# A change to a kernel

A Trainium2 kernel in raw Bass. Each change is traced through the code before it is run; then its result is given, and at the end why.

## The inputs

From the reference program:

~~~python
kernel_name = 'mk_gps_d1_gnn_r8_794c06'
~~~

The reference program's inputs, by name, type and shape:

~~~text
x: float32 [6250, 256]
src: int32 [100000]
dst: int32 [100000]
edge_attr_16: float32 [100000, 16]
edge_attr_4: float32 [100000, 4]
L0_gnn_W_n: float32 [256, 256]
L0_gnn_attn_l: float32 [8, 32, 4]
L0_gnn_attn_r: float32 [8, 32, 4]
L0_gnn_attn_m: float32 [8, 16, 4]
L0_mix_w_qkv: float32 [1536, 256]
L0_mix_w_out: float32 [256, 512]
L0_mix_b_out: float32 [256]
L0_ffn_router_w: float32 [8, 256]
L0_ffn_w1: float32 [8, 682, 256]
L0_ffn_w2: float32 [8, 256, 682]
L0_ffn_w3: float32 [8, 682, 256]
~~~

## The kernel

This version passes the check below. Parts that the changes do not touch are left out, as marked.

~~~python
from contextlib import ExitStack
import numpy as np
import concourse.bass as bass
from concourse import mybir
P = 128
F32 = mybir.dt.float32
I32 = mybir.dt.int32
ALU = mybir.AluOpType
ACT = mybir.ActivationFunctionType
AX = mybir.AxisListType
ds = bass.ds
NODES, DIM = 6250, 256
EDGES, EPRO, TYPES = 100000, 16, 4
GHEADS, GDIM = 8, 32
MHEADS, MDIM = 8, 64
INNER = MHEADS * MDIM
# ... lines 17 to 20 left out
NT = 2 * -(-NODES // (2 * P))
NP = NT * P
KC = DIM // P
ET = 7
GROUP = ET * P
NG = 4 * -(-EDGES // (4 * GROUP))
# ... lines 27 to 29 left out
NWIN = NT - 1
HT = GHEADS * TYPES
ROW = DIM + HT
AGG = DIM + GHEADS
HC = 6
HW = -(-HID // HC)
HP = HC * HW
SENT = DIM + 2
BLK = 2 * P
CAP = NP + BLK
NBLK = 2 * -(-((2 * NODES + EXPERTS * (BLK - 1)) // BLK) // 2)
TRASH = float(1 << 20)
def build(nc, x, src, dst, dst_first, dst_last, dst_head, dst_tail, dst_before, dst_after, dst_cols, mask, epro,
          w_n, w_nT, attn_lr, attn_m, w_kvT, w_q, w_oT, b_out, router, w1T, w3T, w2T, out):
    xnT_d = nc.dram_tensor("xn_transposed", [NT, P, KC * P], F32).ap()
    table = nc.dram_tensor("node_table", [NP, ROW], F32).ap()
    er_table = nc.dram_tensor("right_scores", [NP, HT], F32).ap()
    pens_d = nc.dram_tensor("chain_penalties", [NG + 2, 4 * P], F32).ap()
    agg_d = nc.dram_tensor("aggregate", [2 * NP, AGG], F32)
    with ExitStack() as ctx:
        ident = ctx.enter_context(nc.sbuf_tensor("ident", [P, P], F32))
        iota_row = ctx.enter_context(nc.sbuf_tensor("iota_row", [P, P], F32))
        iota_col = ctx.enter_context(nc.sbuf_tensor("iota_col", [P, 1], F32))
        zeros = ctx.enter_context(nc.sbuf_tensor("zeros", [P, 512], F32))
# ... lines 54 to 69 stand in the diff
def tools(nc, ctx, tag):
    def sb(name, shape, dt=F32):
        return ctx.enter_context(nc.sbuf_tensor(f"{tag}_{name}", shape, dt))
    def ps(name):
        return ctx.enter_context(nc.psum_tensor(f"{tag}_{name}", [P, 512], F32))
    taken = []
    ctx.callback(lambda: (nc.clear_and_free_semaphores(taken), nc.all_engine_barrier()))
    def sem(name):
        taken.append(nc.alloc_semaphore(f"{tag}_{name}"))
        return taken[-1]
    passed = sem("passed")
    def hold(eng):
        eng.sem_inc(passed, 1)
    def sems(name, n=2):
        return [sem(f"{name}{j}") for j in range(n)]
    return sb, ps, sem, sems, hold
def constants(nc, ident, iota_row, iota_col, zeros, eps_col):
    with ExitStack() as ctx:
        sb, ps, sem, sems, hold = tools(nc, ctx, "const")
        row_i, col_i = sb("row_i", [P, P], I32), sb("col_i", [P, 1], I32)
        blank, counted = sem("blank"), sem("counted")
        block = ctx.enter_context(nc.Block())
        @block.gpsimd
        def _(pool):
            pool.memset(zeros[:, :], 0.0)
            pool.memset(eps_col[:, :], EPS)
            pool.memset(ident[:, :], 0.0).then_inc(blank, 1)
            pool.iota(row_i[:, :], [[1, P]], base=0, channel_multiplier=0).then_inc(counted, 1)
            pool.iota(col_i[:, :], [[1, 1]], base=0, channel_multiplier=1).then_inc(counted, 1)
            pool.wait_ge(blank, 1)
            pool.affine_select(out=ident[:, :], in_=ident[:, :], compare_op=ALU.not_equal, fill=1.0,
                               base=0, pattern=[[-1, P]], channel_multiplier=1)
        @block.vector
        def _(dve):
# ... lines 104 to 143 stand in the diff
                    pool.wait_ge(xT_ok[b], i + 1)
                    pool.dma_start(xnT_d[ds(t, 1), :, :].rearrange("o p n -> (o p) n"),
                                   xT[:, b, :, :].rearrange("p k n -> p (k n)")).then_inc(stored[b], 16)
                    pool.wait_ge(proj_ok[b], i + 1)
# ... lines 148 to 249 stand in the diff
            dve.tensor_scalar(wmean[:, :], wmean[:, :], 1.0 / MDIM, None, ALU.mult).then_inc(centre, 1)
# ... lines 251 to 274 stand in the diff
            pd = pdots[:, :].rearrange("p (q n) -> p q n", q=PAIRS)
            for h in range(2):
                s = slice(h * MDIM, (h + 1) * MDIM)
# ... lines 278 to 306 stand in the diff
                for q in range(PAIRS):
# ... lines 308 to 339 stand in the diff
          ident, iota_row, iota_col, zeros, table, er_table, pens_d, agg_d):
    GA = NG + 2
    H, TT = GHEADS, TYPES
    with ExitStack() as ctx:
        sb, ps, sem, sems, hold = tools(nc, ctx, "edge")
        src_all, dst_i, dstf = sb("src_all", [P, NG, ET], I32), sb("dst_i", [P, NG, ET], I32), sb("dstf", [P, NG, ET])
        mask_all = sb("mask_all", [P, NG, ET, TT])
        first_i, last_i = sb("first_i", [P, GA], I32), sb("last_i", [P, GA], I32)
        first_f, wcol, span, last_ind = sb("first_f", [P, GA]), sb("wcol", [P, GA]), sb("span", [P, GA]), sb("last_ind", [P, GA])
        rel = sb("rel", [P, NG, ET])
        widest_f, widest = sb("widest_f", [P, 1]), sb("widest", [P, 1], I32)
        pen_prev, pen_next, pen_head, pen_tail = (sb(n, [P, GA, ET]) for n in ("pprev", "pnext", "phead", "ptail"))
        chain_i, chain_f = sb("chain_i", [GA, 4, P], I32), sb("chain_f", [GA, 4, P])
        chain_eq, chain_pen = sb("chain_eq", [GA, 3, P]), sb("chain_pen", [GA, 4, P])
        e0 = sb("e0", [1, P])
        wneg, one, gap = sb("wneg", [P, GA]), sb("one", [P, 1]), sb("gap", [WINDOW, 2, GROUP])
        dstb, oht, oh = sb("dstb", [P, 2, GROUP], I32), sb("oht", [P, 2, GROUP]), sb("oh", [P, 2, ET, P])
        erw, pens = sb("erw", [P, 2, HT]), sb("pens", [H, 2, 4, P])
# ... lines 358 to 360 left out
        z, e, f1, b1, m, m2, q = (sb(n, [P, 2, w]) for n, w in (("z", ET * HT), ("e", H * ET), ("f1", H * ET), ("b1", H * ET),
# ... lines 362 to 364 left out
        fd, fac, cs = sb("fd", [1, 2, H]), sb("fac", [1, 2, H]), sb("cs", [1, 2, AGG])
        osum = sb("osum", [P, 2, AGG])
        pR, pA, pO, pC = [ps("R0"), ps("R1")], [ps("A0"), ps("A1")], [ps("O0"), ps("O1")], ps("C")
        pB = ps("B")
        indices_in, chain_in, small_in = sem("indices_in"), sem("chain_in"), sem("small_in")
        pre, chained, pens_stored = sem("pre"), sem("chained"), sem("pens_stored")
        ready = sem("ready")
        cols_in, feats_in, pens_in, oht_ok, oh_ok, r_done, z_ok, zm_ok, s_ok, e_ok, f_ok, b_ok, m_ok, tails_up = (
            sems(n) for n in ("cols_in", "feats_in", "pens_in", "oht", "oh", "r_done", "z", "zm", "s", "e", "f", "b", "m", "tails_up"))
        seed_ok, rscan_ok, lscan_ok, c_ok, d_ok, cd_up, uc_ok, ud_ok, m2_ok, m3_ok, q_ok, fd_ok, fac_ok, cs_ok = (
            sems(n) for n in ("seed", "rscan", "lscan", "c", "d", "cd_up", "uc", "ud", "m2", "m3", "q", "fd", "fac", "cs"))
        gap_ok = sems("gap")
        penx_ok, osum_ok, stored, carry_up = (sems(n) for n in ("penx", "osum", "stored", "carry_up"))
        idx_ok, gathered, p_ok, msg_ok, out_done = (sems(n, NBUF) for n in ("idx", "gathered", "p", "msg", "out_done"))
# ... lines 379 to 384 left out
        def wait_sums_of_two_before(eng, i, b):
            eng.wait_ge(out_done[(b + 2) % 4], i + b // 2)
        narrow = ExitStack()
        block = narrow.enter_context(nc.Block())
        @block.sync
        def _(sp):
            sp.dma_start(src_all[:, :, :], src).then_inc(indices_in, 16)
            sp.dma_start(dst_i[:, :, :], dst).then_inc(indices_in, 16)
            sp.dma_start(first_i[:, :], dst_first.to_broadcast([P, GA])).then_inc(indices_in, 16)
            sp.dma_start(last_i[:, :], dst_last.to_broadcast([P, GA])).then_inc(indices_in, 16)
# ... lines 395 to 402 left out
            def load(g, c, u):
                w = sp.value_load(dst_first[0:1, ds(g, 1)], min_val=0, max_val=NP - P)
                sp.wait_ge(oht_ok[c], u)
                hold(sp)
                sp.dma_start(dstb[:, c, :], dst_cols[ds(g, 1), :].to_broadcast([P, GROUP])).then_inc(cols_in[c], 16)
                sp.wait_ge(r_done[c], u)
                hold(sp)
                sp.dma_start(oht[WINDOW:P, c, :], epro[:, ds(g * GROUP, GROUP)]).then_inc(feats_in[c], 16)
                sp.dma_start(erw[0:WINDOW, c, :], er_table[ds(w, WINDOW), :]).then_inc(feats_in[c], 16)
                sp.wait_ge(c_ok[c], u)
                sp.wait_ge(d_ok[c], u)
                hold(sp)
                sp.dma_start(pens[:, c, :, :], pens_d[ds(g, 1), :].rearrange("g (k p) -> g k p", k=4)
                             .to_broadcast([H, 4, P])).then_inc(pens_in[c], 16)
            def store(g, c, u):
                w = sp.value_load(dst_first[0:1, ds(g, 1)], min_val=0, max_val=NP - P)
                sp.wait_ge(osum_ok[c], u + 1)
                hold(sp)
                sp.wait_ge(stored[1 - c], 16 * (u + c))
                hold(sp)
                sp.dma_start(agg_d[ds(w, P), :], osum[:, c, :]).then_inc(stored[c], 16)
            load(0, 0, 0)
            load(1, 1, 0)
            @turns(sp, NG // 4)
            def _(i):
                for b in range(4):
                    g, c, u = 4 * i + b, b % 2, 2 * i + b // 2
                    if not (is_first(i) and b < 2):
                        store(g - 2, c, u - 1)
                    load(g + 2, c, u + 1)
            for c in range(2):
                store(NG - 2 + c, c, NG // 2 - 1)
            for c in range(2):
                sp.wait_ge(stored[c], 16 * (NG // 2))
# ... lines 437 to 440 left out
        def _(pool):
            pool.wait_ge(indices_in, 64)
            @turns(pool, NG // 4)
            def _(i):
                for b in range(4):
                    g = 4 * i + b
                    pool.wait_ge(out_done[b], i)
                    pool.tensor_copy(idx[:, b, :], src_all[:, ds(g, 1), :].rearrange("p o t -> p (o t)")).then_inc(idx_ok[b], 1)
                    pool.wait_ge(idx_ok[b], i + 1)
                    hold(pool)
                    for t in range(ET):
                        pool.indirect_dma_start(G[:, b, t, :], None, table, bass.IndirectOffsetOnAxis(idx[:, b, t:t + 1], 0)
                                                ).then_inc(gathered[b], 16)
        @block.vector
        def _(dve):
# ... lines 456 to 465 left out
            then(dve.tensor_tensor(span[:, :], span[:, :], first_f[:, :], ALU.subtract))
            then(dve.tensor_reduce(widest_f[:, :], span[:, :], AX.X, ALU.max))
# ... lines 468 to 470 left out
            then(dve.tensor_scalar(wneg[:, :], wcol[:, :], -1.0, None, ALU.mult))
            then(dve.memset(one[:, :], 1.0))
            then(dve.tensor_tensor(rel[:, :, :], dstf[:, :, :], first_f[:, 0:NG].rearrange("p (g o) -> p g o", o=1)
                                   .to_broadcast([P, NG, ET]), ALU.subtract))
# ... lines 475 to 478 left out
            then(dve.tensor_tensor(pen_head[:, 0:NG, :], dstf[:, :, :], dstf[:, :, 0:1].to_broadcast([P, NG, ET]), ALU.is_equal))
# ... lines 480 to 496 left out
            def step(i, b, front, back):
# ... lines 498 to 502 left out
                if front:
                    dve.wait_ge(gathered[b], 16 * ET * (i + 1))
                    dve.wait_ge(r_done[c], u + 1)
                    dve.tensor_tensor(z[:, c, :].rearrange("p (t n) -> p t n", t=ET), G[:, b, :, DIM:ROW],
                                      pR[c][:, 0:ET * HT].rearrange("p (t n) -> p t n", t=ET), ALU.add).then_inc(z_ok[c], 1)
# ... lines 508 to 513 left out
                if front:
                    mk = mask_all[:, ds(g, 1), :, :].rearrange("p o t (h y) -> p (o t) h y", h=1).to_broadcast([P, ET, H, TT])
                    dve.wait_ge(z_ok[c], u + 1)
                    dve.tensor_tensor(z4, z4, mk, ALU.mult).then_inc(zm_ok[c], 1)
                if back:
                    dve.wait_ge(uc_ok[cp], up + 1)
                    dve.wait_ge(m_ok[cp], up + 1)
                    dve.tensor_tensor(m2[:, cp, :], m[:, cp, :], uc[:, cp, :], ALU.max).then_inc(m2_ok[cp], 1)
                if front:
                    dve.wait_ge(zm_ok[c], u + 1)
                    dve.tensor_reduce(e[:, c, :].rearrange("p (h t) -> p t h", h=H), z4, AX.X, ALU.add).then_inc(s_ok[c], 1)
# ... lines 525 to 528 left out
                if front:
                    dve.wait_ge(s_ok[c], u + 1)
                    dve.scalar_tensor_tensor(e[:, c, :], e[:, c, :], SLOPE, e[:, c, :], ALU.mult, ALU.max).then_inc(e_ok[c], 1)
                if back:
                    dve.wait_ge(m3_ok[cp], up + 1)
                    dve.tensor_tensor(q[:, cp, :], e[:, cp, :], m3[:, cp, :], ALU.subtract).then_inc(q_ok[cp], 1)
                    dve.tensor_tensor(fd[:, cp, :], pB[0:1, cp * 2 * H:cp * 2 * H + H], m_ht[4][0:1, :, 0], ALU.subtract).then_inc(fd_ok[cp], 1)
                if front:
# ... lines 537 to 541 left out
                    dve.tensor_tensor(m[:, c, :], f1[:, c, :], b1[:, c, :], ALU.max).then_inc(m_ok[c], 1)
                if back:
                    g4 = G[:, bp, :, 0:DIM].rearrange("p t (h d) -> p t h d", h=H)
                    dve.wait_ge(p_ok[bp], ip + 1)
                    dve.tensor_tensor(g4, g4, G[:, bp, :, DIM:AGG].rearrange("p t (h o) -> p t h o", o=1)
                                      .to_broadcast([P, ET, H, GDIM]), ALU.mult).then_inc(msg_ok[bp], 1)
# ... lines 548 to 569 left out
                if back:
# ... lines 571 to 574 left out
                    dve.tensor_tensor(cs[:, cp, 0:DIM].rearrange("p (h d) -> p h d", h=H), pC[0:1, 0:DIM].rearrange("p (h d) -> p h d", h=H),
                                      fac[:, cp, :].rearrange("p (h o) -> p h o", o=1).to_broadcast([1, H, GDIM]), ALU.mult).then_inc(cs_ok[cp], 1)
                    dve.tensor_tensor(cs[:, cp, DIM:AGG], pC[0:1, DIM:AGG], fac[:, cp, :], ALU.mult).then_inc(cs_ok[cp], 1)
            @turns(dve, NG // 4)
            def _(i):
                for b in range(4):
                    step(i, b, True, not (is_first(i) and b == 0))
            step(NG // 4, 0, False, True)
        @block.scalar
        def _(act):
            act.wait_ge(ready, 1)
            def one_hot_nodes(i, b):
                g, c, u = place(i, b)
                act.wait_ge(cols_in[c], 16 * u + 16)
                act.activation(gap[:, c, :], dstb[0:WINDOW, c, :], ACT.Abs, bias=wneg[0:WINDOW, ds(g, 1)]).then_inc(gap_ok[c], 1)
                act.wait_ge(gap_ok[c], u + 1)
                act.wait_ge(r_done[c], u)
                act.activation(oht[0:WINDOW, c, :], gap[:, c, :], ACT.Relu, bias=one[0:WINDOW, 0:1], scale=-1.0).then_inc(oht_ok[c], 1)
# ... lines 593 to 626 left out
            def _(i):
                for b in range(4):
                    step(i, b, True, not (is_first(i) and b < 1), not (is_first(i) and b < 2))
# ... lines 630 to 632 left out
        def _(pe):
            pe.wait_ge(ready, 1)
            pe.wait_ge(small_in, 48)
            def scores(i, b):
# ... lines 637 to 640 left out
                for t in range(ET):
                    last = pe.matmul(pR[c][:, t * HT:(t + 1) * HT], oht[:, c, t * P:(t + 1) * P], erw[:, c, :], start=True, stop=True)
# ... lines 643 to 690 left out
            def _(i):
                for b in range(4):
                    step(i, b, True, not (is_first(i) and b < 1), not (is_first(i) and b < 2))
# ... lines 694 to 699 left out
def edges_of_wide_groups(nc, widest, src_all, dst_i, dst_first, rel, span, mask_all, edge_pens, e0, features, erw, pens,
# ... lines 701 to 703 left out
    with ExitStack() as ctx:
        sb, ps, sem, sems, hold = tools(nc, ctx, "wide")
# ... lines 706 to 713 left out
        cleared, loaded, gathered, indexed, edge_scores, spread = (
            sem(n) for n in ("cleared", "loaded", "gathered", "indexed", "edge_scores", "spread"))
        scored, scanned, tails_up, chain_scanned, turned, turned_back, shifted, scaled, weighted, fac_ok, fd_ok = (
            sem(n) for n in ("scored", "scanned", "tails_up", "chain_scanned", "turned", "turned_back", "shifted", "scaled",
                             "weighted", "fac", "fd"))
        messages, carried_ok, oh_ok, moved, summed, kept_ok, last_up, stored, osum_ok = (
            sem(n) for n in ("messages", "carried", "oh", "moved", "summed", "kept", "last_up", "stored", "osum"))
        block = ctx.enter_context(nc.Block())
# ... lines 722 to 904 left out
def feed_forward(nc, x, xnT_d, agg_d, mix, b_out, router, w1T, w3T, w2T, ident, eps_col, zeros, out):
    E = EXPERTS
# ... lines 907 to 914 left out
def combine(nc, x, xnT_d, agg_d, mix, b_out, router, ident, eps_col, x2_d, sent_d, counts):
    E = EXPERTS
    with ExitStack() as ctx:
        sb, ps, sem, sems, hold = tools(nc, ctx, "comb")
        xt, ag, xT = sb("x", [P, 2, DIM]), sb("agg", [P, 2, AGG]), sb("xT", [P, 2, KC * P])
        bias, rw, iota8 = sb("bias", [P, DIM]), sb("rw", [P, KC, E]), sb("iota8", [P, E])
# ... lines 921 to 923 left out
        stats, mv, sd, rs = sb("stats", [P, 2, 6]), sb("mv", [P, 2, 2]), sb("sd", [P, 2]), sb("rs", [P, 2])
        xn, xT2 = sb("xn", [P, 2, DIM]), sb("xT2", [P, 2, KC * P])
# ... lines 926 to 929 left out
        pm, pT, pl = [ps("m0"), ps("m1")], [ps("T0"), ps("T1")], [ps("l0"), ps("l1")]
        const_in, counted, iota_ok = sem("const_in"), sem("counted"), sem("iota_ok")
        tile_in, mixed, turned, xT2_ok, routed, stored, sd_ok, x2_ok, xn_ok, mv_ok, pr_ok, nm_ok, lg_ok = (
# ... lines 933 to 942 left out
        block = ctx.enter_context(nc.Block())
        @block.sync
        def _(sp):
            sp.dma_start(bias[:, :], b_out.to_broadcast([P, DIM])).then_inc(const_in, 16)
            sp.dma_start(rw[:, :, :], router.rearrange("(k p) e -> p k e", p=P)).then_inc(const_in, 16)
            @turns(sp, NT // 2)
            def _(i):
                for b in range(2):
                    t = 2 * i + b
                    sp.wait_ge(x2_ok[b], i)
                    hold(sp)
                    sp.dma_start(xt[:, b, :], x[ds(t * P, P), :]).then_inc(tile_in[b], 16)
                    sp.dma_start(ag[:, b, :], agg_d[ds(t * P, P), :]).then_inc(tile_in[b], 16)
                    sp.dma_start(xT[:, b, :], xnT_d[ds(t, 1), :, :].rearrange("o p n -> (o p) n")).then_inc(tile_in[b], 16)
# ... lines 957 to 967 left out
            def _(i):
                for b in range(2):
                    t = 2 * i + b
                    pool.wait_ge(x2_ok[b], i + 1)
                    pool.dma_start(x2_d[ds(t * P, P), :], x2[:, b, :]).then_inc(stored[b], 16)
                    pool.wait_ge(slot_ok[b], i + 1)
                    pool.wait_ge(rows_ok[b], 3 * i + 3)
                    hold(pool)
                    for k in range(2):
                        pool.indirect_dma_start(sent_d, bass.IndirectOffsetOnAxis(slot_i[:, b, k:k + 1], 0), rows[:, b, k, :], None,
                                                bounds_check=E * CAP - 1, oob_is_err=False).then_inc(sent[b], 16)
# ... lines 979 to 1060 left out
        def _(act):
            @turns(act, NT // 2)
            def _(i):
                for b in range(2):
                    act.wait_ge(mv_ok[b], i + 1)
                    act.activation(sd[:, b:b + 1], mv[:, b, 1:2], ACT.Sqrt, bias=eps_col[:, 0:1]).then_inc(sd_ok[b], 1)
                    act.wait_ge(turned[b], i + 1)
                    act.wait_ge(stored[b], 16 * i)
                    act.activation(xT2[:, b, :], pT[b][:, 0:KC * P], ACT.Copy).then_inc(xT2_ok[b], 1)
                    act.wait_ge(sent[b], 32 * i)
                    act.activation(rows[:, b, :, 0:DIM], xn[:, b, :].rearrange("p (o n) -> p o n", o=1).to_broadcast([P, 2, DIM]),
                                   ACT.Copy).then_inc(rows_ok[b], 1)
                    act.wait_ge(nm_ok[b], i + 1)
                    act.activation(pr[:, b, :], lg[:, b, :], ACT.Exp, bias=nm[:, b:b + 1]).then_inc(pr_ok[b], 1)
        @block.tensor
        def _(pe):
# ... lines 1077 to 1079 left out
            def _(i):
                for b in range(2):
                    pe.wait_ge(tile_in[b], 48 * i + 48)
                    pe.wait_ge(x2_ok[b], i)
                    for k in range(KC):
                        last = pe.matmul(pm[b][:, 0:DIM], xT[:, b, k * P:(k + 1) * P], mix[:, k, :], start=(k == 0), stop=(k == KC - 1))
# ... lines 1086 to 1088 left out
                    for k in range(KC):
                        last = pe.transpose(pT[b][:, k * P:(k + 1) * P], xn[:, b, k * P:(k + 1) * P], ident[:, :])
# ... lines 1091 to 1093 left out
                    for k in range(KC):
                        last = pe.matmul(pl[b][:, 0:E], xT2[:, b, k * P:(k + 1) * P], rw[:, k, :], start=(k == 0), stop=(k == KC - 1))
# ... lines 1096 to 1100 left out
def experts(nc, sent_d, counts, w1T, w3T, w2T, ident, zeros, y_d):
    E, TB = EXPERTS, BLK // P
    with ExitStack() as ctx:
        sb, ps, sem, sems, hold = tools(nc, ctx, "ffn")
        w1, w3, w2 = sb("w1", [P, 2, KC, HP]), sb("w3", [P, 2, KC, HP]), sb("w2", [HW, 2, HC, DIM])
        xr, xT, y = sb("xr", [P, 2, TB, SENT]), sb("xT", [P, 2, KC, BLK]), sb("y", [P, 2, TB, DIM])
# ... lines 1107 to 1115 left out
        ph1, ph3, py, pT = [ps("h1a"), ps("h1b")], [ps("h3a"), ps("h3b")], [ps("ya"), ps("yb")], [ps("Ta"), ps("Tb")]
        counted, own, table_ok, filled = sem("counted"), sem("own"), sem("table_ok"), sem("filled")
        w_in, x_in, turned, xT_ok, y_up, y_ok, stored = (sems(n) for n in ("w_in", "x_in", "turned", "xT", "y_up", "y", "stored"))
# ... lines 1119 to 1121 left out
        block = ctx.enter_context(nc.Block())
        @block.gpsimd
        def _(pool):
            pool.iota(cap_i[:, :], [[CAP, E]], base=0, channel_multiplier=0).then_inc(counted, 1)
            pool.iota(step_i[:, :], [[BLK, J]], base=0, channel_multiplier=0).then_inc(counted, 1)
            pool.iota(blk_i[:, :], [[1, NBLK]], base=0, channel_multiplier=0).then_inc(counted, 1)
            pool.iota(filler[:, :, DIM:DIM + 1].bitcast(I32), [[0, TB], [0, 1]], base=2 * NP, channel_multiplier=0).then_inc(counted, 1)
            @turns(pool, NBLK // 2)
            def _(i):
                for b in range(2):
                    pool.wait_ge(y_ok[b], TB * i + TB)
                    hold(pool)
                    for tt in range(TB):
                        pool.indirect_dma_start(y_d, bass.IndirectOffsetOnAxis(xr[:, b, tt, DIM:DIM + 1].bitcast(I32), 0),
                                                y[:, b, tt, :], None, bounds_check=2 * NODES - 1, oob_is_err=False).then_inc(stored[b], 16)
            for b in range(2):
                pool.wait_ge(stored[b], 16 * TB * (NBLK // 2))
# ... lines 1139 to 1211 left out
        def _(act):
            def transposed(i, b):
                act.wait_ge(turned[b], i + 1)
                act.activation(xT[:, b, :, :].rearrange("p k n -> p (k n)"), pT[b][:, :], ACT.Copy).then_inc(xT_ok[b], 1)
            @turns(act, NBLK // 2)
            def _(i):
                for b in range(2):
                    transposed(i, b)
                    for g in range(3):
                        q = (3 * b + g) % 2
                        nq = 3 * i + (3 * b + g) // 2
                        act.wait_ge(h_up[q], nq + 1)
                        act.activation(s1[:, q, :, :].rearrange("p c n -> p (c n)"), ph1[q][0:HW, :], ACT.Silu).then_inc(s_ok[q], 1)
        @block.tensor
        def _(pe):
            def transposes(i, b):
                pe.wait_ge(x_in[b], 16 * i + 16)
                pe.wait_ge(xT_ok[b], i)
                for k in range(KC):
                    for tt in range(TB):
                        last = pe.transpose(pT[b][:, k * BLK + tt * P:k * BLK + (tt + 1) * P], xr[:, b, tt, k * P:(k + 1) * P], ident[:, :])
                last.then_inc(turned[b], 1)
            def hidden(i, b, g):
                q = (3 * b + g) % 2
                for w, p in ((w1, ph1), (w3, ph3)):
                    for m in range(2):
                        for k in range(KC):
                            c0 = (2 * g + m) * HW
                            last = pe.matmul(p[q][0:HW, m * BLK:(m + 1) * BLK], w[:, b, k, c0:c0 + HW], xT[:, b, k, :],
                                             start=(k == 0), stop=(k == KC - 1))
                last.then_inc(h_up[q], 1)
            def outputs(s, b, g):
                pe.wait_ge(h_ok[g], s + 1)
                for tt in range(TB):
                    for m in range(2):
                        last = pe.matmul(py[tt][:, 0:DIM], h[:, g, m, tt * P:(tt + 1) * P], w2[:, b, 2 * g + m, :],
# ... lines 1248 to 1270 left out
def finish(nc, x2_d, y_d, out):
    W = 4
    whole = NODES // (W * P)
    spans = [(r, min(P, NODES - r)) for r in range(whole * W * P, NODES, P)]
    with ExitStack() as ctx:
        sb, ps, sem, sems, hold = tools(nc, ctx, "fin")
        xt, yt, ys = sb("x", [P, 2, W, DIM]), sb("y", [P, 2, W, 2, DIM]), sb("ys", [P, 2, W, DIM])
        tile_in, sum_ok, done, stored = (sems(n) for n in ("tile_in", "sum", "done", "stored"))
        block = ctx.enter_context(nc.Block())
        steps = [(j * W * P, W, P) for j in range(whole)] + [(r, 1, n) for r, n in spans]
        @block.sync
        def _(sp):
            for j, (r, w, n) in enumerate(steps):
                b = j % 2
                sp.wait_ge(stored[b], 16 * (j // 2))
                sp.dma_start(xt[0:n, b, 0:w, :], x2_d[r:r + w * n, :].rearrange("(p w) d -> p w d", w=w)).then_inc(tile_in[b], 16)
                sp.dma_start(yt[0:n, b, 0:w, :, :], y_d[2 * r:2 * (r + w * n), :].rearrange("(p w k) d -> p w k d", w=w, k=2)).then_inc(tile_in[b], 16)
        @block.vector
        def _(dve):
            for j, (r, w, n) in enumerate(steps):
                b = j % 2
                dve.wait_ge(tile_in[b], 32 * (j // 2) + 32)
                dve.wait_ge(stored[b], 16 * (j // 2))
                dve.tensor_tensor(ys[0:n, b, 0:w, :], yt[0:n, b, 0:w, 0, :], yt[0:n, b, 0:w, 1, :], ALU.add).then_inc(sum_ok[b], 1)
                dve.wait_ge(sum_ok[b], j // 2 + 1)
                dve.tensor_tensor(ys[0:n, b, 0:w, :], ys[0:n, b, 0:w, :], xt[0:n, b, 0:w, :], ALU.add).then_inc(done[b], 1)
        @block.scalar
        def _(act):
            for j, (r, w, n) in enumerate(steps):
                b = j % 2
                act.wait_ge(done[b], j // 2 + 1)
                act.dma_start(out[r:r + w * n, :].rearrange("(p w) d -> p w d", w=w), ys[0:n, b, 0:w, :]).then_inc(stored[b], 16)
            for b in range(2):
                act.wait_ge(stored[b], 16 * ((len(steps) + 1 - b) // 2))
# ... lines 1305 to 1314 left out
    before = np.concatenate([np.full(1, -1, dst.dtype), tail[:-1]])
    after = np.concatenate([head[1:], np.full(1, -1, dst.dtype)])
    chain = [rows(v.reshape(NG, P), NG + 2) for v in (head, tail, before, after)]
    first, last = rows(grouped[:, 0, 0], NG + 2)[None], rows(grouped[:, -1, -1], NG + 2)[None]
# ... lines 1319 to 1322 left out
    lr = np.zeros((GHEADS, GDIM, 2, GHEADS, TYPES), np.float32)
# ... lines 1324 to 1338 left out
        attn_lr=lr.reshape(DIM, 2 * HT), attn_m=attn_m, w_kvT=w_qkv[INNER:].T, w_q=w_qkv[:INNER],
        w_oT=a["L0_mix_w_out"].T, b_out=a["L0_mix_b_out"][None], router=a["L0_ffn_router_w"].T,
# ... lines 1341 to 1348 left out
~~~

## The check

Each version is built for the chip and then run in the instruction-level simulator with its race detector on. The run must end, and the outputs must be finite and agree with the reference within bounds. A version can fail by a data race, a semaphore race, a deadlock, NaN or inf, wrong values, a read of memory that it has not written, or a refusal by the build. The simulator fills memory that was never written with NaN and refuses most reads of bytes that still belong to an earlier tile.

## Change 1, to the kernel above

~~~diff
--- before.py
+++ after.py
@@ -54,16 +54,17 @@
         eps_col = ctx.enter_context(nc.sbuf_tensor("eps_col", [P, 1], F32))
         mix = ctx.enter_context(nc.sbuf_tensor("mix_matrix", [P, KC, DIM], F32))
         constants(nc, ident, iota_row, iota_col, zeros, eps_col)
-        project_nodes(nc, x, w_n, w_nT, attn_lr, ident, eps_col, zeros, xnT_d, table, er_table, agg_d)
-        mix_matrix(nc, xnT_d, w_kvT, w_q, w_oT, zeros, eps_col, mix)
+        project_and_mix(nc, x, w_n, w_nT, attn_lr, w_kvT, w_q, w_oT, ident, eps_col, zeros, xnT_d, table, er_table, agg_d, mix)
         edges(nc, src, dst, dst_first, dst_last, dst_head, dst_tail, dst_before, dst_after, dst_cols, mask, epro,
               attn_m, ident, iota_row, iota_col, zeros, table, er_table, pens_d, agg_d)
         feed_forward(nc, x, xnT_d, agg_d, mix, b_out, router, w1T, w3T, w2T, ident, eps_col, zeros, out)
-def turns(eng, count):
+def turns(eng, count, last=False):
     def run(body):
         body(0)
-        with eng.Fori(1, count) as i:
+        with eng.Fori(1, count - last) as i:
             body(i)
+        if last:
+            body(count - 1)
     return run
 def is_first(i):
     return isinstance(i, int) and i == 0
@@ -104,40 +105,64 @@
             dve.wait_ge(counted, 2)
             dve.tensor_copy(iota_row[:, :], row_i[:, :])
             dve.tensor_copy(iota_col[:, :], col_i[:, :])
-def project_nodes(nc, x, w_n, w_nT, attn_lr, ident, eps_col, zeros, xnT_d, table, er_table, agg_d):
+def project_and_mix(nc, x, w_n, w_nT, attn_lr, w_kvT, w_q, w_oT, ident, eps_col, zeros, xnT_d, table, er_table, agg_d, mix):
     WID = DIM + 2 * HT
+    KV = 2 * INNER
+    PAIRS = INNER // P
+    GROUPS = KV // MDIM
+    TURNS = NT // 2
     with ExitStack() as ctx:
         sb, ps, sem, sems, hold = tools(nc, ctx, "proj")
         wn_T, lr = sb("wnT", [P, KC, DIM]), sb("lr", [P, KC, 2 * HT])
         wcat = sb("wcat", [P, KC, WID])
+        wkv, wmean = sb("wkv", [P, KC, KV]), sb("wmean", [P, KC * GROUPS])
+        wq, wo = sb("wq", [P, PAIRS, DIM]), sb("wo", [P, PAIRS, DIM])
         xt, xn = sb("x", [P, 2, DIM]), sb("xn", [P, 2, DIM])
         stats, mv = sb("stats", [P, 2, 6]), sb("mv", [P, 2, 2])
         sd, rs = sb("sd", [P, 2]), sb("rs", [P, 2])
         xT, proj = sb("xT", [P, 2, KC, P]), sb("proj", [P, 2, WID])
-        pT, pP = [ps("T0"), ps("T1")], [ps("P0"), ps("P1")]
-        weights_in, scores_folded, wcat_ready = sem("weights_in"), sem("scores_folded"), sem("wcat_ready")
+        sq, var, kv_sd = sb("sq", [P, 2, KV]), sb("var", [P, 2, GROUPS]), sb("kv_sd", [P, 2, GROUPS])
+        sdp, rr = sb("sdp", [P, 2, MHEADS]), sb("rr", [P, 2, MHEADS])
+        kn, vc = sb("kn", [P, 2, INNER]), sb("vc", [P, 2, INNER])
+        dT, t1 = sb("dotsT", [P, PAIRS, P]), sb("t1", [P, PAIRS, DIM])
+        pT, pP, pdots = ps("T"), [ps("P0"), ps("P1")], ps("dots")
+        pkv = [[ps("k0"), ps("v0")], [ps("k1"), ps("v1")]]
+        weights_in, scores_folded, wcat_ready, centre, centred, cleared = (
+            sem(n) for n in ("weights_in", "scores_folded", "wcat_ready", "centre", "centred", "cleared"))
         x_in, stats_ok, mv_ok, sd_ok, rs_ok, xn_ok, turned, xT_ok, projected, proj_ok, stored = (
             sems(n) for n in ("x_in", "stats", "mv", "sd", "rs", "xn", "turned", "xT", "projected", "proj_ok", "stored"))
-        cleared = sem("cleared")
+        kv_ok, sq_ok, var_ok, kv_sd_ok, sdp_ok, rr_ok, kn_ok, vc_ok, dots_ok = (
+            sems(n) for n in ("kv", "sq", "var", "kv_sd", "sdp", "rr", "kn", "vc", "dots"))
+        dots_done, dT_zero, dT_ok, t1_done, t1_ok, m_done, m_ok = (
+            sem(n) for n in ("dots_done", "dT_zero", "dT_ok", "t1_done", "t1_ok", "m_done", "m_ok"))
+        def other(i, b, d):
+            return i + (b + d) // 2, (b + d) % 2
+        def exists(i, b, d):
+            return not isinstance(i, int) or 0 <= 2 * i + b + d < NT
         block = ctx.enter_context(nc.Block())
         @block.sync
         def _(sp):
+            def load(i, b):
+                sp.wait_ge(xn_ok[b], i)
+                hold(sp)
+                sp.dma_start(xt[:, b, :], x[ds((2 * i + b) * P, P), :]).then_inc(x_in[b], 16)
+            load(0, 0)
+            load(0, 1)
             sp.dma_start(wn_T[:, :, :], w_nT.rearrange("(k p) n -> p k n", p=P)).then_inc(weights_in, 16)
             sp.dma_start(lr[:, :, :], attn_lr.rearrange("(k p) n -> p k n", p=P)).then_inc(weights_in, 16)
             sp.dma_start(wcat[:, :, 0:DIM], w_n.rearrange("(k p) n -> p k n", p=P)).then_inc(weights_in, 16)
-            for t in range(NT):
-                sp.dma_start(agg_d[t * P:(t + 1) * P, :], zeros[:, 0:AGG]).then_inc(cleared, 16)
-            @turns(sp, NT // 2)
-            def _(i):
-                for b in range(2):
-                    t = 2 * i + b
-                    sp.wait_ge(xn_ok[b], i)
-                    hold(sp)
-                    sp.dma_start(xt[:, b, :], x[ds(t * P, P), :]).then_inc(x_in[b], 16)
-            sp.wait_ge(cleared, 16 * NT)
+            sp.dma_start(wkv[:, :, :], w_kvT.rearrange("(k p) n -> p k n", p=P)).then_inc(weights_in, 16)
+            sp.dma_start(wq[:, :, :], w_q.rearrange("(k p) n -> p k n", p=P)).then_inc(weights_in, 16)
+            sp.dma_start(wo[:, :, :], w_oT.rearrange("(k p) n -> p k n", p=P)).then_inc(weights_in, 16)
+            sp.dma_start(agg_d[0:NP, :].rearrange("(t p) n -> p t n", p=P), zeros[:, 0:AGG].rearrange("p (o n) -> p o n", o=1)
+                         .to_broadcast([P, NT, AGG])).then_inc(cleared, 16)
+            with sp.Fori(1, TURNS) as i:
+                for b in range(2):
+                    load(i, b)
+            sp.wait_ge(cleared, 16)
         @block.gpsimd
         def _(pool):
-            @turns(pool, NT // 2)
+            @turns(pool, TURNS)
             def _(i):
                 for b in range(2):
                     t = 2 * i + b
@@ -148,102 +173,50 @@
                     pool.dma_start(table[ds(t * P, P), :], proj[:, b, 0:ROW]).then_inc(stored[b], 16)
                     pool.dma_start(er_table[ds(t * P, P), :], proj[:, b, ROW:WID]).then_inc(stored[b], 16)
             for b in range(2):
-                pool.wait_ge(stored[b], 48 * (NT // 2))
+                pool.wait_ge(stored[b], 48 * TURNS)
         @block.vector
         def _(dve):
+            def moments(i, b):
+                dve.wait_ge(x_in[b], 16 * i + 16)
+                dve.bn_stats(stats[:, b, :], xt[:, b, :]).then_inc(stats_ok[b], 1)
+                dve.wait_ge(stats_ok[b], i + 1)
+                hold(dve)
+                dve.bn_aggr(mv[:, b, :], stats[:, b, :]).then_inc(mv_ok[b], 1)
+            def normalise(i, b):
+                dve.wait_ge(sd_ok[b], i + 1)
+                dve.reciprocal(rs[:, b:b + 1], sd[:, b:b + 1]).then_inc(rs_ok[b], 1)
+                dve.wait_ge(rs_ok[b], i + 1)
+                dve.wait_ge(turned[b], i)
+                dve.tensor_scalar(xn[:, b, :], xt[:, b, :], mv[:, b, 0:1], rs[:, b:b + 1],
+                                  ALU.subtract, ALU.mult).then_inc(xn_ok[b], 1)
+            def variances(i, b):
+                dve.wait_ge(sq_ok[b], 2 * i + 2)
+                dve.tensor_reduce(var[:, b, :], sq[:, b, :].rearrange("p (g d) -> p g d", d=MDIM), AX.X,
+                                  ALU.add).then_inc(var_ok[b], 1)
+            def scale_keys(i, b):
+                dve.wait_ge(kv_sd_ok[b], i + 1)
+                dve.tensor_tensor(sdp[:, b, :], kv_sd[:, b, 0:MHEADS], kv_sd[:, b, MHEADS:GROUPS],
+                                  ALU.mult).then_inc(sdp_ok[b], 1)
+                dve.wait_ge(sdp_ok[b], i + 1)
+                dve.reciprocal(rr[:, b, :], sdp[:, b, :]).then_inc(rr_ok[b], 1)
+                dve.wait_ge(rr_ok[b], i + 1)
+                dve.wait_ge(dots_ok[b], i)
+                dve.tensor_tensor(kn[:, b, :].rearrange("p (g d) -> p g d", d=MDIM),
+                                  pkv[b][0][:, :].rearrange("p (g d) -> p g d", d=MDIM),
+                                  rr[:, b, :].rearrange("p (g o) -> p g o", o=1).to_broadcast([P, MHEADS, MDIM]),
+                                  ALU.mult).then_inc(kn_ok[b], 1)
+            def keep_projection(i, b):
+                dve.wait_ge(projected[b], i + 1)
+                dve.wait_ge(stored[b], 48 * i)
+                dve.tensor_copy(proj[:, b, :], pP[b][:, 0:WID]).then_inc(proj_ok[b], 1)
+            moments(0, 0)
+            normalise(0, 0)
+            moments(0, 1)
+            normalise(0, 1)
             dve.wait_ge(scores_folded, 1)
             for k in range(KC):
                 dve.tensor_copy(wcat[:, k, DIM:WID], pP[0][:, k * 2 * HT:(k + 1) * 2 * HT]).then_inc(wcat_ready, 1)
-            @turns(dve, NT // 2)
-            def _(i):
-                for b in range(2):
-                    t = 2 * i + b
-                    dve.wait_ge(x_in[b], 16 * i + 16)
-                    dve.bn_stats(stats[:, b, :], xt[:, b, :]).then_inc(stats_ok[b], 1)
-                    dve.wait_ge(stats_ok[b], i + 1)
-                    hold(dve)
-                    dve.bn_aggr(mv[:, b, :], stats[:, b, :]).then_inc(mv_ok[b], 1)
-                    dve.wait_ge(sd_ok[b], i + 1)
-                    dve.reciprocal(rs[:, b:b + 1], sd[:, b:b + 1]).then_inc(rs_ok[b], 1)
-                    dve.wait_ge(rs_ok[b], i + 1)
-                    dve.wait_ge(turned[b], i)
-                    dve.tensor_scalar(xn[:, b, :], xt[:, b, :], mv[:, b, 0:1], rs[:, b:b + 1],
-                                      ALU.subtract, ALU.mult).then_inc(xn_ok[b], 1)
-                    dve.wait_ge(projected[b], i + 1)
-                    dve.wait_ge(stored[b], 48 * i)
-                    dve.tensor_copy(proj[:, b, :], pP[b][:, 0:WID]).then_inc(proj_ok[b], 1)
-        @block.scalar
-        def _(act):
-            @turns(act, NT // 2)
-            def _(i):
-                for b in range(2):
-                    t = 2 * i + b
-                    act.wait_ge(mv_ok[b], i + 1)
-                    act.activation(sd[:, b:b + 1], mv[:, b, 1:2], ACT.Sqrt, bias=eps_col[:, 0:1]).then_inc(sd_ok[b], 1)
-                    act.wait_ge(turned[b], i + 1)
-                    act.wait_ge(stored[b], 48 * i)
-                    act.activation(xT[:, b, :, :].rearrange("p k n -> p (k n)"), pT[b][:, 0:KC * P],
-                                   ACT.Copy).then_inc(xT_ok[b], 1)
-        @block.tensor
-        def _(pe):
-            pe.wait_ge(weights_in, 48)
-            for m in range(KC):
-                for k in range(KC):
-                    last = pe.matmul(pP[0][:, m * 2 * HT:(m + 1) * 2 * HT], wn_T[:, k, m * P:(m + 1) * P],
-                                     lr[:, k, :], start=(k == 0), stop=(k == KC - 1))
-            last.then_inc(scores_folded, 1)
-            pe.wait_ge(wcat_ready, KC)
-            @turns(pe, NT // 2)
-            def _(i):
-                for b in range(2):
-                    t = 2 * i + b
-                    pe.wait_ge(xn_ok[b], i + 1)
-                    pe.wait_ge(xT_ok[b], i)
-                    for k in range(KC):
-                        last = pe.transpose(pT[b][:, k * P:(k + 1) * P], xn[:, b, k * P:(k + 1) * P], ident[:, :])
-                    last.then_inc(turned[b], 1)
-                    pe.wait_ge(xT_ok[b], i + 1)
-                    pe.wait_ge(proj_ok[b], i)
-                    for k in range(KC):
-                        last = pe.matmul(pP[b][:, 0:WID], xT[:, b, k, :], wcat[:, k, :],
-                                         start=(k == 0), stop=(k == KC - 1))
-                    last.then_inc(projected[b], 1)
-def mix_matrix(nc, xnT_d, w_kvT, w_q, w_oT, zeros, eps_col, mix):
-    KV = 2 * INNER
-    PAIRS = INNER // P
-    GROUPS = KV // MDIM
-    with ExitStack() as ctx:
-        sb, ps, sem, sems, hold = tools(nc, ctx, "mix")
-        wkv, wmean = sb("wkv", [P, KC, KV]), sb("wmean", [P, KC * GROUPS])
-        wq, wo = sb("wq", [P, PAIRS, DIM]), sb("wo", [P, PAIRS, DIM])
-        xT = sb("xT", [P, 2, KC * P])
-        sq, var, sd = sb("sq", [P, 2, KV]), sb("var", [P, 2, GROUPS]), sb("sd", [P, 2, GROUPS])
-        sdp, rr = sb("sdp", [P, 2, MHEADS]), sb("rr", [P, 2, MHEADS])
-        kn, vc = sb("kn", [P, 2, INNER]), sb("vc", [P, 2, INNER])
-        dT, t1 = sb("dotsT", [P, PAIRS, P]), sb("t1", [P, PAIRS, DIM])
-        pkv = [[ps("k0"), ps("v0")], [ps("k1"), ps("v1")]]
-        pdots, pm = ps("dots"), [ps("m0"), ps("m1")]
-        weights_in, centre, centred = sem("weights_in"), sem("centre"), sem("centred")
-        xT_in, kv_ok, sq_ok, var_ok, sd_ok, sdp_ok, rr_ok, kn_ok, vc_ok, dots_ok = (
-            sems(n) for n in ("xT_in", "kv", "sq", "var", "sd", "sdp", "rr", "kn", "vc", "dots"))
-        dots_done, dT_zero, dT_ok, t1_done, t1_ok, m_done, m_ok = (
-            sem(n) for n in ("dots_done", "dT_zero", "dT_ok", "t1_done", "t1_ok", "m_done", "m_ok"))
-        block = ctx.enter_context(nc.Block())
-        @block.sync
-        def _(sp):
-            sp.dma_start(wkv[:, :, :], w_kvT.rearrange("(k p) n -> p k n", p=P)).then_inc(weights_in, 16)
-            sp.dma_start(wq[:, :, :], w_q.rearrange("(k p) n -> p k n", p=P)).then_inc(weights_in, 16)
-            sp.dma_start(wo[:, :, :], w_oT.rearrange("(k p) n -> p k n", p=P)).then_inc(weights_in, 16)
-            @turns(sp, NT // 2)
-            def _(i):
-                for b in range(2):
-                    t = 2 * i + b
-                    sp.wait_ge(kv_ok[b], i)
-                    hold(sp)
-                    sp.dma_start(xT[:, b, :], xnT_d[ds(t, 1), :, :].rearrange("o p n -> (o p) n")).then_inc(xT_in[b], 16)
-        @block.vector
-        def _(dve):
-            dve.wait_ge(weights_in, 48)
+            dve.wait_ge(weights_in, 96)
             w3 = wkv[:, :, :].rearrange("p k (g d) -> p (k g) d", d=MDIM)
             dve.tensor_reduce(wmean[:, :], w3, AX.X, ALU.add).then_inc(centre, 1)
             dve.wait_ge(centre, 1)
@@ -251,24 +224,20 @@
             dve.wait_ge(centre, 2)
             dve.tensor_tensor(w3, w3, wmean[:, :].rearrange("p (g o) -> p g o", o=1).to_broadcast([P, KC * GROUPS, MDIM]),
                               ALU.subtract).then_inc(centred, 1)
-            @turns(dve, NT // 2)
-            def _(i):
-                for b in range(2):
-                    t = 2 * i + b
-                    dve.wait_ge(sq_ok[b], 2 * i + 2)
-                    dve.tensor_reduce(var[:, b, :], sq[:, b, :].rearrange("p (g d) -> p g d", d=MDIM), AX.X,
-                                      ALU.add).then_inc(var_ok[b], 1)
-                    dve.wait_ge(sd_ok[b], i + 1)
-                    dve.tensor_tensor(sdp[:, b, :], sd[:, b, 0:MHEADS], sd[:, b, MHEADS:GROUPS],
-                                      ALU.mult).then_inc(sdp_ok[b], 1)
-                    dve.wait_ge(sdp_ok[b], i + 1)
-                    dve.reciprocal(rr[:, b, :], sdp[:, b, :]).then_inc(rr_ok[b], 1)
-                    dve.wait_ge(rr_ok[b], i + 1)
-                    dve.wait_ge(dots_ok[b], i)
-                    dve.tensor_tensor(kn[:, b, :].rearrange("p (g d) -> p g d", d=MDIM),
-                                      pkv[b][0][:, :].rearrange("p (g d) -> p g d", d=MDIM),
-                                      rr[:, b, :].rearrange("p (g o) -> p g o", o=1).to_broadcast([P, MHEADS, MDIM]),
-                                      ALU.mult).then_inc(kn_ok[b], 1)
+            @turns(dve, TURNS, last=True)
+            def _(i):
+                for b in range(2):
+                    if exists(i, b, -1):
+                        variances(*other(i, b, -1))
+                    if exists(i, b, 2):
+                        moments(*other(i, b, 2))
+                    if exists(i, b, -1):
+                        scale_keys(*other(i, b, -1))
+                    if exists(i, b, 2):
+                        normalise(*other(i, b, 2))
+                    keep_projection(i, b)
+            variances(TURNS - 1, 1)
+            scale_keys(TURNS - 1, 1)
             dve.memset(dT[:, :, :], 0.0).then_inc(dT_zero, 1)
             dve.wait_ge(dT_zero, 1)
             dve.wait_ge(dots_done, 1)
@@ -278,29 +247,73 @@
                 dve.tensor_copy(dT[s, :, s], pd[s, :, s]).then_inc(dT_ok, 1)
             for q in range(PAIRS):
                 dve.wait_ge(t1_done, q + 1)
-                dve.tensor_copy(t1[:, q, :], pm[q % 2][:, 0:DIM]).then_inc(t1_ok, 1)
+                dve.tensor_copy(t1[:, q, :], pP[q % 2][:, 0:DIM]).then_inc(t1_ok, 1)
             for c in range(KC):
                 dve.wait_ge(m_done, c + 1)
-                dve.tensor_scalar(mix[:, c, :], pm[c][:, 0:DIM], 1.0 / NODES, None, ALU.mult).then_inc(m_ok, 1)
+                dve.tensor_scalar(mix[:, c, :], pP[c][:, 0:DIM], 1.0 / NODES, None, ALU.mult).then_inc(m_ok, 1)
         @block.scalar
         def _(act):
-            @turns(act, NT // 2)
-            def _(i):
-                for b in range(2):
-                    t = 2 * i + b
-                    act.wait_ge(kv_ok[b], i + 1)
-                    act.wait_ge(var_ok[b], i)
-                    for h in range(2):
-                        act.activation(sq[:, b, h * INNER:(h + 1) * INNER], pkv[b][h][:, :], ACT.Square).then_inc(sq_ok[b], 1)
-                    act.wait_ge(dots_ok[b], i)
-                    act.activation(vc[:, b, :], pkv[b][1][:, :], ACT.Copy).then_inc(vc_ok[b], 1)
-                    act.wait_ge(var_ok[b], i + 1)
-                    act.activation(sd[:, b, :], var[:, b, :], ACT.Sqrt, bias=eps_col[:, 0:1],
-                                   scale=1.0 / MDIM).then_inc(sd_ok[b], 1)
+            def deviation(i, b):
+                act.wait_ge(mv_ok[b], i + 1)
+                act.activation(sd[:, b:b + 1], mv[:, b, 1:2], ACT.Sqrt, bias=eps_col[:, 0:1]).then_inc(sd_ok[b], 1)
+            def keep_turned(i, b):
+                act.wait_ge(turned[b], i + 1)
+                act.wait_ge(stored[b], 48 * i)
+                act.wait_ge(kv_ok[b], i)
+                act.activation(xT[:, b, :, :].rearrange("p k n -> p (k n)"), pT[:, b * KC * P:(b + 1) * KC * P],
+                               ACT.Copy).then_inc(xT_ok[b], 1)
+            def squares(i, b):
+                act.wait_ge(kv_ok[b], i + 1)
+                act.wait_ge(var_ok[b], i)
+                for h in range(2):
+                    act.activation(sq[:, b, h * INNER:(h + 1) * INNER], pkv[b][h][:, :], ACT.Square).then_inc(sq_ok[b], 1)
+            def keep_values(i, b):
+                act.wait_ge(dots_ok[b], i)
+                act.activation(vc[:, b, :], pkv[b][1][:, :], ACT.Copy).then_inc(vc_ok[b], 1)
+            def key_deviations(i, b):
+                act.wait_ge(var_ok[b], i + 1)
+                act.activation(kv_sd[:, b, :], var[:, b, :], ACT.Sqrt, bias=eps_col[:, 0:1],
+                               scale=1.0 / MDIM).then_inc(kv_sd_ok[b], 1)
+            deviation(0, 0)
+            deviation(0, 1)
+            keep_turned(0, 0)
+            @turns(act, TURNS, last=True)
+            def _(i):
+                for b in range(2):
+                    if exists(i, b, -1):
+                        squares(*other(i, b, -1))
+                    if exists(i, b, 1):
+                        keep_turned(*other(i, b, 1))
+                    if exists(i, b, -1):
+                        keep_values(*other(i, b, -1))
+                        key_deviations(*other(i, b, -1))
+                    if exists(i, b, 2):
+                        deviation(*other(i, b, 2))
+            squares(TURNS - 1, 1)
+            keep_values(TURNS - 1, 1)
+            key_deviations(TURNS - 1, 1)
         @block.tensor
         def _(pe):
-            pe.wait_ge(centred, 1)
-            pe.matmul(pdots[:, :], zeros[:, 0:P], zeros[:, :], start=True, stop=False, skip_group_check=True)
+            def turn_nodes(i, b):
+                pe.wait_ge(xn_ok[b], i + 1)
+                pe.wait_ge(xT_ok[b], i)
+                for k in range(KC):
+                    last = pe.transpose(pT[:, (b * KC + k) * P:(b * KC + k + 1) * P], xn[:, b, k * P:(k + 1) * P], ident[:, :])
+                last.then_inc(turned[b], 1)
+            def project(i, b):
+                pe.wait_ge(xT_ok[b], i + 1)
+                pe.wait_ge(proj_ok[b], i)
+                for k in range(KC):
+                    last = pe.matmul(pP[b][:, 0:WID], xT[:, b, k, :], wcat[:, k, :], start=(k == 0), stop=(k == KC - 1))
+                last.then_inc(projected[b], 1)
+            def keys_and_values(i, b):
+                pe.wait_ge(kn_ok[b], i)
+                pe.wait_ge(vc_ok[b], i)
+                for h in range(2):
+                    for k in range(KC):
+                        last = pe.matmul(pkv[b][h][:, :], xT[:, b, k, :], wkv[:, k, h * INNER:(h + 1) * INNER],
+                                         start=(k == 0), stop=(k == KC - 1))
+                last.then_inc(kv_ok[b], 1)
             def dots(i, b):
                 pe.wait_ge(kn_ok[b], i + 1)
                 pe.wait_ge(vc_ok[b], i + 1)
@@ -308,32 +321,39 @@
                     last = pe.matmul(pdots[:, q * P:(q + 1) * P], vc[:, b, q * P:(q + 1) * P],
                                      kn[:, b, q * P:(q + 1) * P], start=False, stop=False, skip_group_check=True)
                 last.then_inc(dots_ok[b], 1)
-                return last
-            @turns(pe, NT // 2)
-            def _(i):
-                for b in range(2):
-                    t = 2 * i + b
-                    pe.wait_ge(xT_in[b], 16 * i + 16)
-                    pe.wait_ge(kn_ok[b], i)
-                    pe.wait_ge(vc_ok[b], i)
-                    for h in range(2):
-                        for k in range(KC):
-                            last = pe.matmul(pkv[b][h][:, :], xT[:, b, k * P:(k + 1) * P],
-                                             wkv[:, k, h * INNER:(h + 1) * INNER], start=(k == 0), stop=(k == KC - 1))
-                    last.then_inc(kv_ok[b], 1)
-                for b in range(2):
-                    dots(i, b)
+            pe.wait_ge(weights_in, 96)
+            for m in range(KC):
+                for k in range(KC):
+                    last = pe.matmul(pP[0][:, m * 2 * HT:(m + 1) * 2 * HT], wn_T[:, k, m * P:(m + 1) * P],
+                                     lr[:, k, :], start=(k == 0), stop=(k == KC - 1))
+            last.then_inc(scores_folded, 1)
+            pe.matmul(pdots[:, :], zeros[:, 0:P], zeros[:, :], start=True, stop=False, skip_group_check=True)
+            turn_nodes(0, 0)
+            pe.wait_ge(wcat_ready, KC)
+            pe.wait_ge(centred, 1)
+            @turns(pe, TURNS, last=True)
+            def _(i):
+                for b in range(2):
+                    if exists(i, b, 1):
+                        turn_nodes(*other(i, b, 1))
+                    project(i, b)
+                    keys_and_values(i, b)
+                    if exists(i, b, -1):
+                        dots(*other(i, b, -1))
+            dots(TURNS - 1, 1)
             pe.matmul(pdots[:, :], zeros[:, 0:P], zeros[:, :], start=False, stop=True,
                       skip_group_check=True).then_inc(dots_done, 1)
             pe.wait_ge(dT_ok, 2)
+            pe.wait_ge(proj_ok[0], TURNS)
+            pe.wait_ge(proj_ok[1], TURNS)
             for q in range(PAIRS):
                 if q >= 2:
                     pe.wait_ge(t1_ok, q - 1)
-                pe.matmul(pm[q % 2][:, 0:DIM], dT[:, q, :], wo[:, q, :], start=True, stop=True).then_inc(t1_done, 1)
+                pe.matmul(pP[q % 2][:, 0:DIM], dT[:, q, :], wo[:, q, :], start=True, stop=True).then_inc(t1_done, 1)
             pe.wait_ge(t1_ok, PAIRS)
             for c in range(KC):
                 for q in range(PAIRS):
-                    last = pe.matmul(pm[c][:, 0:DIM], wq[:, q, c * P:(c + 1) * P], t1[:, q, :],
+                    last = pe.matmul(pP[c][:, 0:DIM], wq[:, q, c * P:(c + 1) * P], t1[:, q, :],
                                      start=(q == 0), stop=(q == PAIRS - 1))
                 last.then_inc(m_done, 1)
 def edges(nc, src, dst, dst_first, dst_last, dst_head, dst_tail, dst_before, dst_after, dst_cols, mask, epro, attn_m,
~~~

### Trace

1. The diff, hunk by hunk.
   - `build` calls one `project_and_mix` in place of two functions.
   - `turns` gains `last`, which peels the final trip.
   - The two tool sets merge. PSUM becomes `T`, `P0`, `P1`, `dots`, `k0`, `v0`, `k1`, `v1`; the two `pT` banks become one, with columns split by parity.
   - The sync block reorders loads, raises `weights_in` to six DMAs, and clears `agg_d` with one broadcast DMA.
   - Vector, scalar and tensor bodies become helpers, skewed by -1, +1 and +2 tiles.
   - The final products move from `pm` to `pP`, with two new waits on `proj_ok`.

2. Trip arithmetic. NODES is 6250, so NT = 50, TURNS = 25, NP = 6400. With `last=True`, `turns` runs `body(0)`, Fori over 1..23, then `body(24)`.
   - `other(i, 0, -1)` gives (i-1, 1); `other(i, 1, 1)` gives (i+1, 0).
   - `exists(0, 0, -1)` tests -1 and is false.
   - `exists(24, 1, 1)` tests 50 and is false, as does `exists(24, 0, 2)`.
   - In the Fori, the greatest index is 2*23+1+2 = 49, which is a tile. No tile is skipped or doubled, and tile 49's tail is issued after the loop.

3. Space. Eight PSUM tensors of 2 KiB fill exactly eight banks. The large SBUF buffers sum to about 13.3K fp32 per partition, near 53 KiB, far below the limit. WID = 256+64 = 320 columns fits a bank.

4. Sync block. `agg_d[0:NP, :]` viewed as `p t n` is [128, 50, 264], and the source repeats `zeros[:, 0:AGG]` 50 times. A DMA source may repeat; each destination element is named once. That is 6400 rows over 16 engines, 400 descriptors each. `cleared` rises by 16 once, and the final wait is 16. `load(i, b)` waits `xn_ok[b] >= i`, so tile 2 replaces `xt[:, 0]` only after normalise(0, 0) has read it. Six weight DMAs make 96, the value both PE and DVE wait for.

5. Could the skew deadlock? Number tiles n.
   - Prologue: DVE normalises tiles 0 and 1 using ACT's two deviations. PE folds scores and turns tile 0. DVE fills `wcat` and centres `wkv`. PE proceeds.
   - n=0: PE turns 1, projects 0, and forms kv 0. ACT keeps turned 1, then runs deviation(2), which needs DVE moments(2); that is at the front of DVE step 0. DVE then normalises 2 and keeps projection 0.
   - n=1: ACT squares(0), then keep_turned(2) needs `stored[0] >= 48`. The pool's third store of tile 0 needs keep_projection(0), already in DVE step 0. DVE scale_keys(0) needs key_deviations(0), later in ACT step 1. PE dots(0) needs kn and vc of 0, both from step 1.
   - Middle n: `keys_and_values(n)` needs kn and vc of n-2, made in step n-1. At the end, variances, squares and dots of tile 49 each have their producers. The chain closes.

6. Are SBUF buffers overwritten too early?
   - `xT[:, b]`: keep_turned(n+1) waits `kv_ok[b]` for n-1; project(n-1) stands before it on PE, where matmuls complete in program order. `stored[b] >= 48 * i` covers the pool's read.
   - `sd`: deviation(n+2) waits `mv_ok`, which follows DVE's earlier `rs_ok` wait.
   - `sq` is guarded by `var_ok[b] >= i`, and `kn` and `vc` by `dots_ok[b] >= i`. `kv_sd` is rewritten after `var_ok` for n, which follows the `sdp_ok` wait for n-2.
   - `xn` waits `turned[b] >= i`. All have a guard.

7. `pP`. Score folding writes `pP[0]`, DVE copies it, and PE waits `wcat_ready` at KC = 2 before project(0). At the end, `pe.wait_ge(proj_ok[0], TURNS)` and its twin reach 25, the count of copies per parity. q=2 waits `t1_ok >= 1` and q=3 waits 2; the `pP[c]` products wait for 4. These close.

8. `pkv` and `pdots`. ACT's squares precede DVE's key scaling through `sq_ok`, `var_ok`, `kv_sd_ok`. The next write of `pkv[b]` waits for kn and vc. `pdots` is touched by PE alone until `dots_done`; its start matmul clears only its own bank, and the transposes clear bits in bank `T`.

9. Bank `T` now holds tile parity 0 in columns 0–255 and parity 1 in 256–511. PE and ACT used separate banks before. Can PE transpose tile n+1 while ACT reads tile n? `turn_nodes` waits only `xn_ok[b]` and `xT_ok[b] >= i`, the latter being for its own parity, tile n-1. The wait on tile n, `pe.wait_ge(xT_ok[b], i + 1)` in `project`, comes after `turn_nodes(n+1)`.

10. Does `xn_ok` for n+1 carry the order indirectly? For n >= 1, deviation(n+1) sits in ACT step n-1 after keep_turned(n), and ScalarE's queue is strict FIFO; normalise(n+1) waits its `sd_ok`. That gives queue order, though the increment belongs to deviation, not to the copy.

11. The first trip differs. ACT's prologue is `deviation(0, 0)`, `deviation(0, 1)`, `keep_turned(0, 0)`. Both `sd_ok` increments precede the copy, so `xn_ok[1] = 1` says nothing about it. Between `turn_nodes(0, 0)` and `turn_nodes(0, 1)`, PE waits `wcat_ready`, `centred`, `xn_ok[1] >= 1` and `xT_ok[1] >= 0`. `wcat_ready` and `centred` come from DVE, whose waits after `normalise(0, 1)` are `scores_folded`, `weights_in` and `centre`. None depends on ACT's copy. Thus ACT's read of `pT[:, 0:256]` and PE's write of `pT[:, 256:512]` share one bank and all four quadrants with no order.

12. How harmful is this? The Trainium skill's PSUM page says a TensorE write and a ScalarE read in one bank and quadrant collide even at disjoint columns, and that the guard must be by bank. In time, DVE's centring over 2048 elements delays tile 1 past a short ACT copy, so an overlap is not certain. The order still rests on duration alone.

13. Weighing. Counts, space, values and the dependency cycle close. The weak place is the shared bank `T`: tile 0's evacuation and tile 1's transposes have no semaphore path between them. A checker that works by ordering at bank grain should meet this on the first trip; one that looks only at bytes or simulated overlap would let it through, and then nothing else found should fail. The forecast is an unordered PSUM bank access, held with moderate confidence.

Verdict before the run: it fails with a data race (chance of passing: 45 in 100).

### Result

The version failed with a data race.

~~~text
PsumBankConflict: PSUM bank conflict (core 0): PE WRITE(proj_T) and the earlier Activation READ(proj_T) both use PSUM bank 0, partitions 0-31, and nothing orders them: the earlier instruction is Activation instruction #3 and engine PE is only synchronized with Activation instructions through #2.
Prior Instruction I-399 : ACT Activation wait:S[proj_kv0]>=0 out=[dt.float32@proj_xT_set:[[512, 128], [1, 256]]] in=[dt.float32@proj_T_set:[[512, 128], [1, 256]], 0, 1, 0] func=ActivationFunctionType.Copy  update:S[proj_xT0]++1
Current Instruction I-509 :  PE Matmult wait:S[proj_xT1]>=0 out=[dt.float32@proj_T_set+256:[[512, 128], [1, 128]]] in=[dt.float32@ident_set:[[128, 128], [1, 128]], dt.float32@proj_xn_set+256:[[512, 128], [1, 128]]] start_tensor_calc=True stop_tensor_calc=True is_transpose=True tile_size=(128, 128) tile_position=(0, 0) 
~~~

## Trying a fix

Steps 9 and 11 already found this fault. I-399, Activation instruction #3, is `keep_turned(0, 0)` reading `proj_T`. I-509 is the tile 1 transpose at `proj_T_set+256`, carrying only `proj_xT1>=0`. PE knows Activation through #2, the two prologue deviations. The slip is the merged bank's parity-only guard in `turn_nodes`.

~~~diff
--- before.py
+++ after.py
@@ -297,4 +297,5 @@
             def turn_nodes(i, b):
                 pe.wait_ge(xn_ok[b], i + 1)
+                pe.wait_ge(xT_ok[1 - b], i + b)
                 pe.wait_ge(xT_ok[b], i)
                 for k in range(KC):
~~~

Before tile (i, 1), PE now waits for copy (i, 0), count i + 1; before tile (i, 0), for copy (i - 1, 1), count i. Every copy thus precedes the next write of bank `T`. No cycle should arise: copy n needs only transposes, stores and `kv_ok` of tile n or earlier, and `project(n)` already waits for it. PSUM space is unchanged. The remaining risk is a second conflict in the skewed schedule that this early message hid. Chance of passing: 87 in 100.

The patched version passed the check.

The pass confirms that every PE write of bank `T` now follows the other parity's copy. The patched version was not run on a chip. The patch cures the fault; no other place needs mending. It gives up any overlap of tile 0's copy with tile 1's transposes. The forecast's "copy n needs only" leaves out the in-order queue: `deviation(0, 1)`, of tile 1, precedes `keep_turned(0, 0)`. It waits on no transpose, so no cycle forms.

## Why change 1 failed

The order between TensorE and another engine has to hold per PSUM bank and 32-partition quadrant, not per column. Both parities of `T` cover all 128 partitions, so they share every quadrant of the bank. The old kernel had `[ps("T0"), ps("T1")]`, a bank for each parity, so a guard on the same parity's copy was enough. In the single `ps("T")` each transpose must also be ordered after the other parity's copy of the tile before, by a wait of its own or through another chain.

By the Trainium skill's PSUM page, a TensorE write and a ScalarE read overlapping in one bank and quadrant raise an error, disjoint columns included, and the read mostly returns wrong data. Whether the two would overlap here depends on durations, which no run shows.

The trace in hindsight. The forecast was right. Step 11 decided it: the prologue's order, with both `sd_ok` increments before the copy, left that pair unordered. Step 9 gave the bank merge and the weak guard. Step 10 holds for the queue order of later tiles: there `deviation` is issued after `keep_turned` of the tile before. The result bears out step 13's reading that the checker goes by order at bank grain and not by bytes. The timing remark in step 12 remains an estimate that no run shows, and the patched version no longer rests on it.

To carry over. When PSUM tiles that had a bank each are packed into one bank and share a quadrant, check that every TensorE write is ordered against the evacuation of the other tile as well, by a direct wait or through a chain, and trace the prologue separately, because an order that the steady loop supplies may be missing there.
